# A change to a kernel

A Trainium2 kernel in raw Bass. Each change is traced through the code before it is run; then its result is given, and at the end why.

## The inputs

From the reference program:

~~~python
kernel_name = 'mk_adj_ffn_d1_adj_r2_54eb05'
~~~

The reference program's inputs, by name, type and shape:

~~~text
x: float32 [1354, 256]
adj: float32 [1354, 1354]
L0_gnn_Wq: float32 [256, 2048]
L0_gnn_Wk: float32 [256, 2048]
L0_gnn_Wv: float32 [256, 2048]
L0_gnn_Wout: float32 [2048, 256]
L0_ffn_Wg: float32 [256, 8]
L0_ffn_bg: float32 [8]
L0_ffn_W1: float32 [8, 256, 1024]
L0_ffn_b1: float32 [8, 1024]
L0_ffn_W2: float32 [8, 1024, 256]
L0_ffn_b2: float32 [8, 256]
~~~

## The kernel

This version passes the check below.

~~~python
from contextlib import ExitStack
import concourse.bass as bass
from concourse import mybir
ALU = mybir.AluOpType
ACT = mybir.ActivationFunctionType
AX = mybir.AxisListType
F32 = mybir.dt.float32
F16 = mybir.dt.float16
I32 = mybir.dt.int32
U32 = mybir.dt.uint32
P = 128
N = 1354
D = 256
H = 8
E = 8
FF = 1024
DT = D // P
FT = FF // P
T = (N + P - 1) // P
TAIL = N - (T - 1) * P
TP = T // 2
NP = T * P
BLOCKS = (2 * N + E * (P - 1)) // P
WIN = N // 8 + 2
PAD = 16
QW = PAD + NP
CH = [(0, 512), (512, 512), (1024, N - 1024)]
PG = [(0, 4), (4, 4), (8, T - 8)]
GROUPS = 15
EPS = 1e-5
S_X = 2.0 ** 8
S_W = 2.0 ** 9
S_Q = 2.0 ** 5
S_V = 2.0 ** 8
S_P = 2.0 ** 12
S_H = 2.0 ** 6
S_LOGIT = S_Q * S_Q * 16.0
S_ACC = S_P * S_V
MASKED = -1.0e6 * S_LOGIT
class Map:
    def __init__(self, arena):
        self.arena, self.at = arena, 0
    def take(self, cols, dt):
        size = 4 if dt in (F32, I32, U32) else 2
        view = self.arena[:, self.at // 2:(self.at + cols * size) // 2]
        self.at += cols * size
        return view if dt == F16 else view.bitcast(dt)
def build(nc, x, adj, Wq, Wk, Wv, Wout, Wg, bg, W1, b1, W2, b2, out, w_split, xs, ys):
    with ExitStack() as ctx:
        def sb(name, shape, dt):
            return ctx.enter_context(nc.sbuf_tensor(name, shape, dt))
        def sem(name):
            return ctx.enter_context(nc.semaphore(name))
        ARENA = 198528 // 2
        arena = sb("arena", [P, ARENA], F16)
        acc = sb("acc", [P, T, D], F32)
        ident = sb("ident", [P, P], F32)
        ident16 = sb("ident16", [P, P], F16)
        wscale = sb("wscale", [P, 1], F32)
        zero = sb("zero", [P, 1], F32)
        b1T = sb("b1T", [P, E * FT], F32)
        sums = sb("sums", [P, T], F32)
        rowmax = sb("rowmax", [P, T], F32)
        chunkmax = sb("chunkmax", [P, 4], F32)
        shift = sb("shift", [P, 1], F32)
        recip = sb("recip", [P, 1], F32)
        norm = sb("norm", [P, 1], F32)
        stats = sb("stats", [P, T, 6], F32)
        meanvar = sb("meanvar", [P, T, 2], F32)
        std = sb("std", [P, T], F32)
        rstd = sb("rstd", [P, T], F32)
        m = Map(arena)
        wqkv = [m.take(2 * DT * H * D, F16).rearrange("p (s f n) -> p s f n", s=2, f=DT) for _ in range(3)]
        wv_s, wk_s, wq_s = wqkv
        xnT = m.take(2 * DT * NP, F16).rearrange("p (s f n) -> p s f n", s=2, f=DT)
        vT = m.take(2 * DT * QW, F16).rearrange("p (s f n) -> p s f n", s=2, f=DT)
        kT = m.take(2 * DT * QW, F16).rearrange("p (s f n) -> p s f n", s=2, f=DT)
        at_q = m.at
        qT = m.take(2 * DT * QW, F16).rearrange("p (s f n) -> p s f n", s=2, f=DT)
        m2 = Map(arena)
        m2.at = at_q
        xn = m2.take(T * D, F32).rearrange("p (t d) -> p t d", d=D)
        vo = m.take(2 * T * D, F16).rearrange("p (s t d) -> p s t d", s=2, d=D)
        wo_s = m.take(2 * DT * D, F16).rearrange("p (s f n) -> p s f n", s=2, f=DT)
        wo_in = m.take(DT * D, F32).rearrange("p (f n) -> p f n", f=DT)
        bias = m.take(T * N, F32).rearrange("p (t n) -> p t n", n=N)
        logits = m.take(N, F32)
        prob = m.take(NP, F32)
        probT = m.take(2 * NP, F16).rearrange("p (s n) -> p s n", s=2)
        stage = m.take(3 * 1024, F32).rearrange("p (s n) -> p s n", s=3)
        assert m.at <= 2 * ARENA, m.at
        split_out = stage[:, 2, :].bitcast(F16).rearrange("p (s n) -> p s n", s=2)
        b1rows = logits[0:E * FT, 0:P]
        masked = stage[:, 0:2, :].rearrange("p s n -> p (s n)")[:, 0:N]
        f = Map(arena)
        we = f.take(E * 8192, F16).rearrange("p (e n) -> p e n", e=E)
        w1_s = [we[:, :, 2048 * s:2048 * (s + 1)].rearrange("p e (f n) -> p e f n", f=DT) for s in range(2)]
        w2_s = [we[:, :, 4096 + 2048 * s:4096 + 2048 * (s + 1)].rearrange("p e (f n) -> p e f n", f=FT)
                for s in range(2)]
        f_xb = f.take(2 * BLOCKS * D, F16)
        xb = f_xb.bitcast(F32).rearrange("p (j d) -> p j d", d=D)
        ynsp = we[:, E - 1, 0:T * 2 * D].rearrange("p (t s d) -> p t s d", s=2, d=D)
        yn = f.take(T * D, F32).rearrange("p (t d) -> p t d", d=D)
        b2bc = f.take(E * D, F32).rearrange("p (e d) -> p e d", d=D)
        hid = f.take(FF, F32)
        hT = f.take(2 * FF, F16).rearrange("p (s f n) -> p s f n", s=2, f=FT)
        xT = f.take(2 * D, F16).rearrange("p (s f n) -> p s f n", s=2, f=DT)
        wg_sb = f.take(DT * E, F32).rearrange("p (f e) -> p f e", f=DT)
        bgbc = f.take(E, F32)
        glog = f.take(T * E, F32).rearrange("p (t e) -> p t e", e=E)
        top8 = f.take(T * E, F32).rearrange("p (t e) -> p t e", e=E)
        idx8 = f.take(T * E, U32).rearrange("p (t e) -> p t e", e=E)
        idxf = f.take(T * E, F32).rearrange("p (t e) -> p t e", e=E)
        one1 = f.take(T * E, F32).rearrange("p (t e) -> p t e", e=E)
        one2 = f.take(T * E, F32).rearrange("p (t e) -> p t e", e=E)
        chosen = f.take((T + 1) * E, F32).rearrange("p (t e) -> p t e", e=E)
        rowok = f.take((T + 1) * E, F32).rearrange("p (t e) -> p t e", e=E)
        slot_e = f.take(T * E, F32).rearrange("p (t e) -> p t e", e=E)
        pick = f.take(T * E, F32).rearrange("p (t e) -> p t e", e=E)
        slotf = f.take(2 * T, F32).rearrange("p (k t) -> p k t", k=2)
        slot = f.take(2 * T, U32).rearrange("p (k t) -> p k t", k=2)
        gate = f.take(2 * T, F32).rearrange("p (k t) -> p k t", k=2)
        gap = f.take(T, F32)
        expgap = f.take(T, F32)
        den = f.take(T, F32)
        countsi = f.take(E, I32)
        padi = f.take(E, I32)
        padf = f.take(E, F32)
        ends = f.take(E, F32)
        base = f.take(E, F32)
        onesr = f.take(E, F32)
        iota_i = f.take(E, I32)
        iota_f = f.take(E, F32)
        jb_i = f.take(BLOCKS, I32)
        jb_f = f.take(BLOCKS, F32)
        jcmp = f.take(BLOCKS * E, F32).rearrange("p (j e) -> p j e", e=E)
        jexp = f.take(BLOCKS, F32)
        block_expert = f.take(BLOCKS, I32)
        tri = f.take(P, F32)
        ones = f.take(P, F32)
        assert f.at <= 2 * ARENA, f.at
        g = Map(arena)
        back = g.take(2 * T * D, F32).rearrange("p (k t d) -> p k t d", k=2, d=D)
        xb16 = f_xb.rearrange("p (j n) -> p j n", n=2 * D)
        ynT = xb.rearrange("p j d -> p (j d)")[:, 0:DT * NP].rearrange("p (f n) -> p f n", f=DT)
        ps = ctx.enter_context(nc.psum_tensor("ps", [P, 8, 512], F32))
        flat = ps[:, :, :].rearrange("p b n -> p (b n)")
        S_BANK, T_BANK, O_BANK = 0, 3, 6
        xt_bank = ps[:, 0, 0:D].bitcast(F16)
        X_BANK, H_BANK, Y_BANK = 0, 1, 3
        names = """consts_ready x_tail_zero x_loaded b1_loaded stats_done meanvar_done var_done std_done rstd_done
            xn_ready xT_done xT_hi xT_lo acc_scaled b1_done b1_ready w_loaded0 w_loaded1 w_loaded2 w_hi w_lo
            masks_made masks_scaled masks_ready pads_ready prob_zero xs_zeroed
            wo_free wo_loaded wo_hi wo_ready proj_done proj_hi proj_lo
            qk_done logits_done chunkmax_done rowmax_ready shift_ready exp_done t_done p_hi p_lo av_done recip_ready norm_ready acc_done
            stage_free piece_loaded0 piece_loaded1 piece_hi piece_scaled piece_split piece_stored
            x1_ready stats2_done meanvar2_done var2_done std2_done rstd2_done yn_ready base_ready ynT_done ynT_ready ynsp_hi ynsp_lo
            gate_in gate_done glog_ready top8_ready idx_ready idxf_ready gap_ready expgap_ready den_ready gate1_ready
            gate_ready onehot_ready chosen_sum chosen_ready rank_done countsi_ready padi_ready padf_ready ends_ready
            base_e_ready slot_e_ready pick_ready slotf_ready slot_ready jcmp_ready jexp_ready jmin_ready block_expert_ready route_consts
            b2_loaded scattered experts_ready ex_T ex_x ex_h gelu_done ex_h_hi ex_h_lo ex_o ys_ready
            ys_stored mix1 out_ready out_stored""".split()
        s = {n: sem(n) for n in names}
        expert_loaded = [sem(f"expert_loaded{e}") for e in range(E)]
        XB = [(0, 1), (1, BLOCKS)]
        xb_in = [sem(f"xb_in{k}") for k in range(len(XB))]
        gathered = [sem(f"gathered{t}") for t in range(T)]
        def head_start(h):
            return 169 * h + h // 4, PAD - (2 * h - 8 * (h // 4))
        assert N // 8 == 169 and N % 8 == 2
        PAIR = [0, 2, 4]
        def pair(k):
            b = PAIR[k % 3]
            return ps[:, b:b + 2, :].rearrange("p b (j n) -> p (b j) n", j=2)
        def group_io(k, part, c0):
            if 8 <= k < 11:
                a, n = PG[k - 8]
                return vo[:, part, a:a + n, :], pair(k)[:, 0:n, :], S_V / (S_Q * S_W)
            buf = vT if k < 4 else kT if k < 8 else qT
            q = k % 4 if k < 8 else k - 11
            rows = buf[:, part, q // 2, bass.ds(c0, 8 * WIN)].rearrange("p (t b) -> p b t", b=8)
            return rows[:, 4 * (q % 2):4 * (q % 2) + 4, :], pair(k)[:, :, 0:WIN], S_Q / (S_X * S_W)
        def col(buf, t):
            return buf[:, bass.ds(t, 1)]
        def sl(buf, t):
            return buf[:, bass.ds(t, 1), :].rearrange("p t n -> p (t n)")
        W1r = W1.rearrange("e k n -> (e k) n")
        W2r = W2.rearrange("e k n -> (e k) n")
        ADJ = [(0, 1), (1, 5), (5, T - 1), (T - 1, T)]
        adj_in = [sem(f"adj_in{k}") for k in range(len(ADJ))]
        block = ctx.enter_context(nc.Block())
        @block.sync
        def _(sp):
            sp.wait_ge(s["x_tail_zero"], 1)
            sp.dma_start(acc[:, 0:T - 1, :], x[0:(T - 1) * P, :].rearrange("(t p) d -> p t d", p=P)).then_inc(s["x_loaded"], 16)
            sp.dma_start(acc[0:TAIL, T - 1, :], x[(T - 1) * P:N, :]).then_inc(s["x_loaded"], 16)
            sp.dma_start(b1rows, b1.rearrange("e (f p) -> (e f) p", p=P)).then_inc(s["b1_loaded"], 16)
            c = 0
            for w in (Wv, Wk, Wq):
                for ft in range(DT):
                    for half in range(2):
                        if c >= 3:
                            sp.wait_ge(s["w_lo"], c - 2)
                        sp.dma_start(stage[:, c % 3, :], w[ft * P:(ft + 1) * P, half * 1024:(half + 1) * 1024]
                                     ).then_inc(s[f"w_loaded{c % 3}"], 16)
                        c += 1
            sp.wait_ge(s["prob_zero"], 1)
            for j in range(0, BLOCKS, 5):
                k = min(5, BLOCKS - j)
                sp.dma_start(xs[j * P:(j + k) * P, :].rearrange("(j p) d -> p j d", p=P),
                             prob[:, 0:k * D].bitcast(F16).rearrange("p (j d) -> p j d", d=2 * D)).then_inc(s["xs_zeroed"], 16)
            with sp.Fori(0, H) as h:
                sp.wait_ge(s["wo_free"], h + 1)
                sp.dma_start(wo_in, Wout[bass.ds(h * D, D), :].rearrange("(f p) n -> p f n", p=P)).then_inc(s["wo_loaded"], 16)
                for q in range(4):
                    sp.wait_ge(s["stage_free"], h * 4 + q + 1)
                    if q < 2:
                        src = W1r[bass.ds(h * D + q * P, P), :]
                        dst = stage[:, q % 2, :]
                    else:
                        src = W2r[bass.ds(h * FF + (q - 2) * 512, 512), :].rearrange("(f p) n -> p f n", p=P)
                        dst = stage[:, q % 2, :].rearrange("p (f n) -> p f n", n=D)
                    sp.dma_start(dst, src).then_inc(s[f"piece_loaded{q % 2}"], 16)
            sp.wait_ge(s["piece_stored"], 16 * 4 * E)
            sp.wait_ge(s["proj_done"], GROUPS * H)
            for e in range(E):
                if e == 4:
                    sp.wait_ge(s["acc_done"], T * H)
                    sp.dma_start(wg_sb, Wg.rearrange("(f p) e -> p f e", p=P)).then_inc(s["gate_in"], 16)
                    sp.dma_start(bgbc, bg.partition_broadcast(P)).then_inc(s["gate_in"], 16)
                    sp.dma_start(b2bc, b2.partition_broadcast(P)).then_inc(s["b2_loaded"], 16)
                if e == E - 1:
                    sp.wait_ge(s["scattered"], 16 * 2 * T)
                sp.dma_start(we[:, e, :].rearrange("p (k n) -> p k n", k=4), w_split[e * P:(e + 1) * P, :, :]).then_inc(expert_loaded[e], 16)
            for e in range(E):
                sp.wait_ge(expert_loaded[e], 16)
                sp.sem_inc(s["experts_ready"], 1)
            with sp.Fori(0, BLOCKS) as j:
                sp.wait_ge(s["ys_ready"], j + 1)
                sp.dma_start(ys[bass.ds(j * P, P), :], xb[:, bass.ds(j, 1), :].rearrange("p j d -> p (j d)")).then_inc(s["ys_stored"], 16)
            with sp.Fori(0, T - 1) as t:
                sp.wait_ge(s["out_ready"], t + 1)
                sp.dma_start(out[bass.ds(t * P, P), :], acc[:, bass.ds(t, 1), :].rearrange("p t d -> p (t d)")).then_inc(s["out_stored"], 16)
            sp.wait_ge(s["out_ready"], T)
            sp.dma_start(out[(T - 1) * P:N, :], acc[0:TAIL, T - 1, :]).then_inc(s["out_stored"], 16)
            sp.wait_ge(s["out_stored"], 16 * T)
        @block.gpsimd
        def _(pool):
            gp = nc.gpsimd
            gp.memset(ident[:], 0.0).then_inc(s["consts_ready"], 1)
            pool.wait_ge(s["consts_ready"], 1)
            gp.affine_select(out=ident[:], in_=ident[:], compare_op=ALU.not_equal, fill=1.0, base=0,
                             pattern=[[-1, P]], channel_multiplier=1).then_inc(s["consts_ready"], 1)
            pool.wait_ge(s["consts_ready"], 2)
            gp.tensor_scalar(ident16[:], ident[:], 1.0, None, ALU.mult).then_inc(s["consts_ready"], 1)
            gp.memset(wscale[:], S_W).then_inc(s["consts_ready"], 1)
            gp.memset(zero[:], 0.0).then_inc(s["consts_ready"], 1)
            gp.memset(prob, 0.0).then_inc(s["prob_zero"], 1)
            gp.memset(bias[:, T - 1, :], 0.0).then_inc(s["masks_made"], 1)
            for k, (a, b) in enumerate(ADJ):
                if k < len(ADJ) - 1:
                    gp.dma_start(bias[:, a:b, :], adj[a * P:b * P, :].rearrange("(t p) n -> p t n", p=P)).then_inc(adj_in[k], 16)
                else:
                    pool.wait_ge(s["masks_made"], 1)
                    gp.dma_start(bias[0:TAIL, a, :], adj[a * P:N, :]).then_inc(adj_in[k], 16)
            pool.wait_ge(s["w_lo"], 12)
            for k, (a, b) in enumerate(ADJ):
                pool.wait_ge(adj_in[k], 16)
                for t in range(a, b):
                    row = bias[:, t, :]
                    gp.tensor_scalar(masked, row, 0.0, MASKED, ALU.is_equal, ALU.mult).then_inc(s["masks_made"], 1)
                    pool.wait_ge(s["masks_made"], t + 2)
                    gp.tensor_scalar(row, row, 2.0 * S_LOGIT, None, ALU.mult).then_inc(s["masks_scaled"], 1)
                    pool.wait_ge(s["masks_scaled"], t + 1)
                    gp.tensor_tensor(row, row, masked, ALU.add).then_inc(s["masks_ready"], 1)
                    pool.wait_ge(s["masks_ready"], t + 1)
            pool.wait_ge(s["consts_ready"], 5)
            gp.memset(chunkmax[:, 3:4], 0.0).then_inc(s["stage_free"], 2)
            with pool.Fori(0, E) as e:
                for q in range(4):
                    n = e * 4 + q
                    src = stage[:, q % 2, :]
                    pool.wait_ge(s[f"piece_loaded{q % 2}"], 32 * e + 16 * (q // 2) + 16)
                    gp.tensor_tensor(src, src, wscale[:].to_broadcast([P, 1024]), ALU.mult).then_inc(s["piece_scaled"], 1)
                    pool.wait_ge(s["piece_scaled"], n + 1)
                    pool.wait_ge(s["piece_stored"], 16 * n)
                    gp.tensor_tensor(split_out[:, 0, :], src, zero[:].to_broadcast([P, 1024]), ALU.add).then_inc(s["piece_hi"], 1)
                    pool.wait_ge(s["piece_hi"], n + 1)
                    gp.tensor_tensor(split_out[:, 1, :], src, split_out[:, 0, :], ALU.subtract).then_inc(s["stage_free"], 1)
                    pool.wait_ge(s["stage_free"], n + 3)
                    a, c = 2 * (q // 2), (q % 2) * 1024
                    dst = w_split[bass.ds(e * P, P), a:a + 2, c:c + 1024]
                    gp.dma_start(dst, split_out).then_inc(s["piece_stored"], 16)
            pool.wait_ge(s["acc_done"], T * H)
            pool.wait_ge(s["piece_stored"], 16 * 4 * E)
            gp.memset(chosen, 0.0).then_inc(s["route_consts"], 1)
            gp.memset(rowok, 1.0).then_inc(s["route_consts"], 1)
            gp.memset(tri, 1.0).then_inc(s["route_consts"], 1)
            gp.memset(ones, 1.0).then_inc(s["route_consts"], 1)
            gp.memset(onesr, 1.0).then_inc(s["route_consts"], 1)
            gp.iota(iota_i, pattern=[[1, E]], base=0, channel_multiplier=0).then_inc(s["route_consts"], 1)
            gp.iota(jb_i, pattern=[[P, BLOCKS]], base=0, channel_multiplier=0).then_inc(s["route_consts"], 1)
            pool.wait_ge(s["route_consts"], 7)
            gp.affine_select(out=rowok, in_=rowok, compare_op=ALU.is_ge, fill=0.0, base=N - 1,
                             pattern=[[-P, T + 1], [0, E]], channel_multiplier=-1).then_inc(s["route_consts"], 1)
            gp.affine_select(out=tri, in_=tri, compare_op=ALU.is_ge, fill=0.0, base=-1,
                             pattern=[[1, P]], channel_multiplier=-1).then_inc(s["route_consts"], 1)
            pool.wait_ge(s["xs_zeroed"], 16 * ((BLOCKS + 4) // 5))
            pool.wait_ge(s["slot_ready"], 1)
            pool.wait_ge(s["ynsp_lo"], 1)
            for k in range(2):
                for t in range(T):
                    rows = P if t < T - 1 else TAIL
                    gp.indirect_dma_start(xs[:, :], bass.IndirectOffsetOnAxis(ap=slot[0:rows, k, t:t + 1], axis=0),
                                          ynsp[0:rows, t, :, :].rearrange("p s d -> p (s d)"), None).then_inc(s["scattered"], 16)
            pool.wait_ge(s["scattered"], 16 * 2 * T)
            pool.wait_ge(s["ynT_done"], TP + 1)
            pool.wait_ge(s["gate_done"], 1)
            for k, (a, b) in enumerate(XB):
                gp.dma_start(xb16[:, a:b, :], xs[a * P:b * P, :].rearrange("(j p) d -> p j d", p=P)).then_inc(xb_in[k], 16)
            pool.wait_ge(s["ys_stored"], 16 * BLOCKS)
            pool.wait_ge(s["ex_o"], BLOCKS)
            for t in range(T):
                for k in range(2):
                    rows = P if t < T - 1 else TAIL
                    gp.indirect_dma_start(back[0:rows, k, t, :], None, ys[:, :],
                                          bass.IndirectOffsetOnAxis(ap=slot[0:rows, k, t:t + 1], axis=0)).then_inc(gathered[t], 16)
        @block.scalar
        def _(act):
            A = nc.scalar
            def copy(dst, src, scale):
                return A.activation(dst, src, ACT.Copy, scale=scale)
            act.wait_ge(s["var_done"], 1)
            A.activation(std[:], std[:], ACT.Sqrt).then_inc(s["std_done"], 1)
            for k in range(TP + 1):
                w = 2 * P if k < TP else P
                act.wait_ge(s["xT_done"], k + 1)
                copy(xnT[:, 0, :, 2 * P * k:2 * P * k + w], ps[:, k, 0:2 * w].rearrange("p (f n) -> p f n", f=DT), S_X
                     ).then_inc(s["xT_hi"], 1)
            for c in range(12):
                act.wait_ge(s[f"w_loaded{c % 3}"], 16 * (c // 3 + 1))
                copy(wqkv[c // 4][:, 0, (c // 2) % 2, (c % 2) * 1024:(c % 2 + 1) * 1024], stage[:, c % 3, :], S_W).then_inc(s["w_hi"], 1)
            def probs(h, t):
                i = h * T + t
                act.wait_ge(s["shift_ready"], i + 1)
                act.wait_ge(s["xs_zeroed"], 16 * ((BLOCKS + 4) // 5))
                A.activation(prob[:, 0:N], logits, ACT.Exp, bias=shift[:], scale=1.0 / S_LOGIT,
                             accum_out=col(sums, t)).then_inc(s["exp_done"], 1)
            def probs_hi(i):
                for g_, (c0, k) in enumerate(PG):
                    act.wait_ge(s["t_done"], 3 * i + g_ + 1)
                    copy(probT[:, 0, c0 * P:(c0 + k) * P], ps[:, T_BANK + g_, 0:k * P], S_P).then_inc(s["p_hi"], 1)
            with act.Fori(0, H) as h:
                _, c0 = head_start(h)
                act.wait_ge(s["wo_loaded"], 16 * h + 16)
                copy(wo_s[:, 0, :, :], wo_in, S_W).then_inc(s["wo_hi"], 1)
                for k in range(GROUPS):
                    act.wait_ge(s["proj_done"], GROUPS * h + k + 1)
                    dst, src, scale = group_io(k, 0, c0)
                    copy(dst, src, scale).then_inc(s["proj_hi"], 1)
                probs(h, 0)
                with act.Fori(0, T - 1) as t:
                    i = h * T + t
                    probs_hi(i)
                    probs(h, t + 1)
                probs_hi(h * T + T - 1)
            act.wait_ge(s["var2_done"], 1)
            A.activation(std[:], std[:], ACT.Sqrt).then_inc(s["std2_done"], 1)
            for k in range(TP + 1):
                w = 2 * P if k < TP else P
                act.wait_ge(s["ynT_done"], k + 1)
                A.activation(ynT[:, :, 2 * P * k:2 * P * k + w], ps[:, k, 0:2 * w].rearrange("p (f n) -> p f n", f=DT),
                             ACT.Copy).then_inc(s["ynT_ready"], 1)
            act.wait_ge(s["gap_ready"], 1)
            A.activation(expgap, gap, ACT.Exp).then_inc(s["expgap_ready"], 1)
            act.wait_ge(s["block_expert_ready"], 1)
            with act.Fori(0, BLOCKS) as j:
                e = A.value_load(block_expert[0:1, bass.ds(j, 1)], min_val=0, max_val=E - 1)
                for ft in range(FT):
                    if ft % 4 == 0:
                        act.wait_ge(s["ex_h"], 2 * j + ft // 4 + 1)
                        act.wait_ge(s["ex_h_lo"], 2 * j + ft // 4 + 1)
                    last = A.activation(hid[:, ft * P:(ft + 1) * P], flat[:, 512 * H_BANK + ft * P:512 * H_BANK + (ft + 1) * P],
                                        ACT.Gelu, bias=b1T[:, bass.ds(e * FT + ft, 1)], scale=1.0 / (S_X * S_W))
                    if ft % 4 == 3:
                        last.then_inc(s["gelu_done"], 1)
        @block.vector
        def _(dve):
            V = nc.vector
            def layernorm(tag, dst, eps_sem):
                with dve.Fori(0, T) as t:
                    V.bn_stats(sl(stats, t), sl(acc, t)).then_inc(s["stats%s_done" % tag], 1)
                dve.wait_ge(s["stats%s_done" % tag], T)
                for t in range(T):
                    V.bn_aggr(meanvar[:, t, :], stats[:, t, :]).then_inc(s["meanvar%s_done" % tag], 1)
                dve.wait_ge(s["meanvar%s_done" % tag], T)
                V.tensor_scalar(std[:], meanvar[:, :, 1], EPS, None, ALU.add).then_inc(s["var%s_done" % tag], 1)
                dve.wait_ge(s["std%s_done" % tag], 1)
                V.reciprocal(rstd[:], std[:]).then_inc(s["rstd%s_done" % tag], 1)
                dve.wait_ge(s["rstd%s_done" % tag], 1)
                with dve.Fori(0, T) as t:
                    mean = meanvar[:, bass.ds(t, 1), 0:1].rearrange("p t k -> p (t k)")
                    V.tensor_scalar(sl(dst, t), sl(acc, t), mean, col(rstd, t), ALU.subtract, ALU.mult).then_inc(eps_sem, 1)
            V.memset(acc[:, T - 1, :], 0.0).then_inc(s["x_tail_zero"], 1)
            dve.wait_ge(s["x_loaded"], 32)
            layernorm("", xn, s["xn_ready"])
            dve.wait_ge(s["xn_ready"], T)
            V.tensor_scalar(acc[:, :, :], acc[:, :, :], S_ACC, None, ALU.mult).then_inc(s["acc_scaled"], 1)
            for k in range(TP + 1):
                w = 2 * P if k < TP else P
                dve.wait_ge(s["xT_hi"], k + 1)
                V.scalar_tensor_tensor(xnT[:, 1, :, 2 * P * k:2 * P * k + w], ps[:, k, 0:2 * w].rearrange("p (f n) -> p f n", f=DT),
                                       S_X, xnT[:, 0, :, 2 * P * k:2 * P * k + w], ALU.mult, ALU.subtract).then_inc(s["xT_lo"], 1)
            dve.wait_ge(s["b1_done"], 1)
            V.tensor_copy(b1T[:], ps[:, 6, 0:E * FT]).then_inc(s["b1_ready"], 1)
            V.memset(qT[:, :, :, PAD + N - 8:QW], 0.0).then_inc(s["pads_ready"], 1)
            V.memset(vT[:, :, :, PAD + N - 8:QW], 0.0).then_inc(s["pads_ready"], 1)
            for c in range(12):
                w = wqkv[c // 4][:, :, (c // 2) % 2, (c % 2) * 1024:(c % 2 + 1) * 1024]
                dve.wait_ge(s["w_hi"], c + 1)
                last = V.scalar_tensor_tensor(w[:, 1, :], stage[:, c % 3, :], S_W, w[:, 0, :], ALU.mult, ALU.subtract)
                last.then_inc(s["w_lo"], 1)
            V.memset(chunkmax[:, 2:3], 0.0).then_inc(s["wo_free"], 1)
            def row_logits(h, t, c):
                i = h * T + t
                c0, w = CH[c]
                dve.wait_ge(s["qk_done"], 3 * i + c + 1)
                if c == 0:
                    dve.wait_ge(s["masks_ready"], t + 1)
                V.tensor_tensor(logits[:, c0:c0 + w], ps[:, S_BANK + c, 0:w],
                                bias[:, bass.ds(t, 1), c0:c0 + w].rearrange("p t n -> p (t n)"), ALU.add).then_inc(s["logits_done"], 1)
            def row_max(h, t, c):
                c0, w = CH[c]
                dve.wait_ge(s["logits_done"], 3 * (h * T + t) + c + 1)
                V.tensor_reduce(chunkmax[:, c:c + 1], logits[:, c0:c0 + w], AX.X, ALU.max).then_inc(s["chunkmax_done"], 1)
            def row_shift(h, t):
                i = h * T + t
                dve.wait_ge(s["chunkmax_done"], 3 * i + 3)
                V.tensor_reduce(col(rowmax, t), chunkmax[:, 0:3], AX.X, ALU.max).then_inc(s["rowmax_ready"], 1)
                dve.wait_ge(s["rowmax_ready"], i + 1)
                V.tensor_scalar(shift[:], col(rowmax, t), -1.0 / S_LOGIT, None, ALU.mult).then_inc(s["shift_ready"], 1)
            def probs_lo(i, g_):
                c0, k = PG[g_]
                dve.wait_ge(s["p_hi"], 3 * i + g_ + 1)
                V.scalar_tensor_tensor(probT[:, 1, c0 * P:(c0 + k) * P], ps[:, T_BANK + g_, 0:k * P], S_P,
                                       probT[:, 0, c0 * P:(c0 + k) * P], ALU.mult, ALU.subtract).then_inc(s["p_lo"], 1)
            def gather_rows(h, t):
                i = h * T + t
                V.reciprocal(recip[:], col(sums, t)).then_inc(s["recip_ready"], 1)
                dve.wait_ge(s["recip_ready"], i + 1)
                V.scalar_tensor_tensor(norm[:], col(rowmax, t), 0.5 * MASKED, recip[:], ALU.is_gt, ALU.mult).then_inc(s["norm_ready"], 1)
                dve.wait_ge(s["norm_ready"], i + 1)
                dve.wait_ge(s["av_done"], i + 1)
                V.scalar_tensor_tensor(sl(acc, t), ps[:, O_BANK, 0:D], norm[:], sl(acc, t), ALU.mult, ALU.add).then_inc(s["acc_done"], 1)
            with dve.Fori(0, H) as h:
                _, c0 = head_start(h)
                dve.wait_ge(s["wo_hi"], h + 1)
                V.scalar_tensor_tensor(wo_s[:, 1, :, :], wo_in, S_W, wo_s[:, 0, :, :], ALU.mult, ALU.subtract).then_inc(s["wo_free"], 1)
                for k in range(GROUPS):
                    dve.wait_ge(s["proj_hi"], GROUPS * h + k + 1)
                    hi, src, scale = group_io(k, 0, c0)
                    lo, _, _ = group_io(k, 1, c0)
                    V.scalar_tensor_tensor(lo, src, scale, hi, ALU.mult, ALU.subtract).then_inc(s["proj_lo"], 1)
                for c in range(3):
                    row_logits(h, 0, c)
                    row_max(h, 0, c)
                row_shift(h, 0)
                with dve.Fori(0, T - 1) as t:
                    i = h * T + t
                    dve.wait_ge(s["exp_done"], i + 1)
                    row_logits(h, t + 1, 0)
                    row_logits(h, t + 1, 1)
                    row_max(h, t + 1, 0)
                    row_max(h, t + 1, 1)
                    for g_ in range(3):
                        probs_lo(i, g_)
                    row_logits(h, t + 1, 2)
                    row_max(h, t + 1, 2)
                    row_shift(h, t + 1)
                    gather_rows(h, t)
                for g_ in range(3):
                    probs_lo(h * T + T - 1, g_)
                gather_rows(h, T - 1)
            dve.wait_ge(s["acc_done"], T * H)
            dve.wait_ge(s["acc_scaled"], 1)
            V.tensor_scalar(acc[:, :, :], acc[:, :, :], 1.0 / S_ACC, None, ALU.mult).then_inc(s["x1_ready"], 1)
            dve.wait_ge(s["x1_ready"], 1)
            layernorm("2", yn, s["yn_ready"])
            dve.wait_ge(s["yn_ready"], T)
            V.tensor_tensor(acc[:, :, :], acc[:, :, :], yn, ALU.add).then_inc(s["base_ready"], 1)
            V.tensor_scalar(ynsp[:, :, 0, :], yn, S_X, None, ALU.mult).then_inc(s["ynsp_hi"], 1)
            dve.wait_ge(s["ynsp_hi"], 1)
            V.scalar_tensor_tensor(ynsp[:, :, 1, :], yn, S_X, ynsp[:, :, 0, :], ALU.mult, ALU.subtract).then_inc(s["ynsp_lo"], 1)
            dve.wait_ge(s["gate_in"], 32)
            dve.wait_ge(s["gate_done"], 1)
            V.tensor_tensor(glog, ps[:, 6, 0:T * E].rearrange("p (t e) -> p t e", e=E),
                            bgbc.unsqueeze(1).to_broadcast([P, T, E]), ALU.add).then_inc(s["glog_ready"], 1)
            dve.wait_ge(s["glog_ready"], 1)
            for t in range(T):
                V.max(top8[:, t, :], glog[:, t, :]).then_inc(s["top8_ready"], 1)
            dve.wait_ge(s["top8_ready"], T)
            V.tensor_tensor(gap, top8[:, :, 1], top8[:, :, 0], ALU.subtract).then_inc(s["gap_ready"], 1)
            for t in range(T):
                V.max_index(idx8[:, t, :], top8[:, t, :], glog[:, t, :]).then_inc(s["idx_ready"], 1)
            dve.wait_ge(s["idx_ready"], T)
            V.tensor_copy(idxf, idx8).then_inc(s["idxf_ready"], 1)
            dve.wait_ge(s["route_consts"], 9)
            V.tensor_copy(iota_f, iota_i).then_inc(s["idxf_ready"], 1)
            V.tensor_copy(jb_f, jb_i).then_inc(s["idxf_ready"], 1)
            dve.wait_ge(s["idxf_ready"], 3)
            for k, one in enumerate((one1, one2)):
                V.tensor_tensor(one, iota_f.unsqueeze(1).to_broadcast([P, T, E]), idxf[:, :, k:k + 1].to_broadcast([P, T, E]),
                                ALU.is_equal).then_inc(s["onehot_ready"], 1)
            dve.wait_ge(s["onehot_ready"], 2)
            V.tensor_tensor(chosen[:, 0:T, :], one1, one2, ALU.add).then_inc(s["chosen_sum"], 1)
            dve.wait_ge(s["chosen_sum"], 1)
            V.tensor_tensor(chosen, chosen, rowok, ALU.mult).then_inc(s["chosen_ready"], 1)
            dve.wait_ge(s["expgap_ready"], 1)
            V.tensor_scalar(den, expgap, 1.0, None, ALU.add).then_inc(s["den_ready"], 1)
            dve.wait_ge(s["den_ready"], 1)
            V.reciprocal(gate[:, 0, :], den).then_inc(s["gate1_ready"], 1)
            dve.wait_ge(s["gate1_ready"], 1)
            V.tensor_tensor(gate[:, 1, :], expgap, gate[:, 0, :], ALU.mult).then_inc(s["gate_ready"], 1)
            rank = ps[:, 7, 0:(T + 1) * E].rearrange("p (t e) -> p t e", e=E)
            dve.wait_ge(s["rank_done"], 1)
            V.tensor_scalar(countsi, rank[:, T, :], float(P - 1), None, ALU.add).then_inc(s["countsi_ready"], 1)
            dve.wait_ge(s["countsi_ready"], 1)
            V.tensor_scalar(padi, countsi, -P, None, ALU.bitwise_and).then_inc(s["padi_ready"], 1)
            dve.wait_ge(s["padi_ready"], 1)
            V.tensor_copy(padf, padi).then_inc(s["padf_ready"], 1)
            dve.wait_ge(s["padf_ready"], 1)
            V.tensor_tensor_scan(ends, onesr, padf, 0.0, ALU.mult, ALU.add).then_inc(s["ends_ready"], 1)
            dve.wait_ge(s["ends_ready"], 1)
            V.tensor_tensor(base, ends, padf, ALU.subtract).then_inc(s["base_e_ready"], 1)
            dve.wait_ge(s["base_e_ready"], 1)
            V.tensor_tensor(slot_e, rank[:, 0:T, :], base.unsqueeze(1).to_broadcast([P, T, E]), ALU.add).then_inc(s["slot_e_ready"], 1)
            dve.wait_ge(s["slot_e_ready"], 1)
            for k, one in enumerate((one1, one2)):
                V.tensor_tensor(pick, one, slot_e, ALU.mult).then_inc(s["pick_ready"], 1)
                dve.wait_ge(s["pick_ready"], k + 1)
                V.tensor_reduce(slotf[:, k, :], pick, AX.X, ALU.add).then_inc(s["slotf_ready"], 1)
                dve.wait_ge(s["slotf_ready"], k + 1)
            V.tensor_copy(slot, slotf).then_inc(s["slot_ready"], 1)
            V.tensor_tensor(jcmp[0:1, :, :], jb_f[0:1, :].unsqueeze(2).to_broadcast([1, BLOCKS, E]),
                            ends[0:1, :].unsqueeze(1).to_broadcast([1, BLOCKS, E]), ALU.is_ge).then_inc(s["jcmp_ready"], 1)
            dve.wait_ge(s["jcmp_ready"], 1)
            V.tensor_reduce(jexp[0:1, :], jcmp[0:1, :, :], AX.X, ALU.add).then_inc(s["jexp_ready"], 1)
            dve.wait_ge(s["jexp_ready"], 1)
            V.tensor_scalar(block_expert[0:1, :], jexp[0:1, :], float(E - 1), None, ALU.min).then_inc(s["block_expert_ready"], 1)
            dve.wait_ge(s["block_expert_ready"], 1)
            def x_parts(j):
                dve.wait_ge(s["ex_T"], j + 1)
                V.tensor_copy(xT.rearrange("p s f n -> p (s f n)"), xt_bank).then_inc(s["ex_x"], 1)
            def h_parts(j):
                for half in range(2):
                    src = hid[:, 512 * half:512 * (half + 1)]
                    hi, lo = (hT[:, k, 4 * half:4 * half + 4, :].rearrange("p f n -> p (f n)") for k in range(2))
                    dve.wait_ge(s["gelu_done"], 2 * j + half + 1)
                    V.tensor_scalar(hi, src, S_H, None, ALU.mult).then_inc(s["ex_h_hi"], 1)
                    dve.wait_ge(s["ex_h_hi"], 2 * j + half + 1)
                    V.scalar_tensor_tensor(lo, src, S_H, hi, ALU.mult, ALU.subtract).then_inc(s["ex_h_lo"], 1)
            def y_rows(j):
                e = V.value_load(block_expert[0:1, bass.ds(j, 1)], min_val=0, max_val=E - 1)
                dve.wait_ge(s["ex_o"], j + 1)
                V.scalar_tensor_tensor(sl(xb, j), ps[:, Y_BANK, 0:D], 1.0 / (S_H * S_W), sl(b2bc, e),
                                       ALU.mult, ALU.add).then_inc(s["ys_ready"], 1)
            V.memset(chunkmax[:, 0:1], 0.0).then_inc(s["ex_h_lo"], 2)
            dve.wait_ge(s["b2_loaded"], 16)
            x_parts(0)
            x_parts(1)
            h_parts(0)
            with dve.Fori(1, BLOCKS - 1) as j:
                x_parts(j + 1)
                y_rows(j - 1)
                h_parts(j)
            y_rows(BLOCKS - 2)
            h_parts(BLOCKS - 1)
            y_rows(BLOCKS - 1)
            for t in range(T):
                rows = P if t < T - 1 else TAIL
                dve.wait_ge(gathered[t], 32)
                V.scalar_tensor_tensor(acc[0:rows, t, :], back[0:rows, 0, t, :], gate[0:rows, 0, t:t + 1], acc[0:rows, t, :],
                                       ALU.mult, ALU.add).then_inc(s["mix1"], 1)
                dve.wait_ge(s["mix1"], t + 1)
                V.scalar_tensor_tensor(acc[0:rows, t, :], back[0:rows, 1, t, :], gate[0:rows, 1, t:t + 1], acc[0:rows, t, :],
                                       ALU.mult, ALU.add).then_inc(s["out_ready"], 1)
        @block.tensor
        def _(pe):
            M = nc.tensor
            def three(dst, lhs, rhs, start, stop):
                for n, (a, b) in enumerate(((0, 0), (1, 0), (0, 1))):
                    last = M.matmul(dst, lhs(a), rhs(b), start=start and n == 0, stop=stop and n == 2)
                return last
            def transposed(src, ready, done):
                for k in range(TP + 1):
                    tiles = 2 if k < TP else 1
                    for j in range(tiles):
                        pe.wait_ge(ready, 2 * k + j + 1)
                        for ft in range(DT):
                            last = M.transpose(ps[:, k, (ft * tiles + j) * P:(ft * tiles + j + 1) * P],
                                               src[:, 2 * k + j, ft * P:(ft + 1) * P], ident[:])
                    last.then_inc(done, 1)
            pe.wait_ge(s["consts_ready"], 3)
            transposed(xn, s["xn_ready"], s["xT_done"])
            pe.wait_ge(s["b1_loaded"], 16)
            M.transpose(ps[:, 6, 0:E * FT], b1rows, ident[0:E * FT, 0:E * FT]).then_inc(s["b1_done"], 1)
            def project(h, k, w, dst_dt, half, t0):
                if k >= 3:
                    pe.wait_ge(s["proj_lo"], GROUPS * h + k - 2)
                dst = pair(k)
                for j in range(4):
                    b = 4 * half + j
                    for ft in range(DT):
                        last = three(dst[:, j, 0:WIN], lambda a: w[:, a, ft, b * D + dst_dt * P:b * D + (dst_dt + 1) * P],
                                     lambda c: xnT[:, c, ft, bass.ds(t0, WIN)], ft == 0, ft == DT - 1)
                last.then_inc(s["proj_done"], 1)
            def project_out(h, k):
                pe.wait_ge(s["proj_lo"], GROUPS * h + k - 2)
                dst = pair(k)
                c0, n = PG[k - 8]
                for j in range(n):
                    at = PAD + (c0 + j) * P
                    for ft in range(DT):
                        last = three(dst[:, j, 0:D], lambda a: vT[:, a, ft, at:at + P], lambda c: wo_s[:, c, ft, :],
                                     ft == 0, ft == DT - 1)
                last.then_inc(s["proj_done"], 1)
            def scores(h, t, c, first=False):
                c0, w = CH[c]
                if not first:
                    pe.wait_ge(s["logits_done"], 3 * (h * T + t) + c - 2)
                at = t * P + PAD
                for ft in range(DT):
                    last = three(ps[:, S_BANK + c, 0:w], lambda a: qT[:, a, ft, bass.ds(at, P)] if not first else qT[:, a, ft, PAD:PAD + P],
                                 lambda b: kT[:, b, ft, PAD + c0:PAD + c0 + w], ft == 0, ft == DT - 1)
                last.then_inc(s["qk_done"], 1)
            def transposes(h, t, g_):
                i = h * T + t
                if g_ == 0:
                    pe.wait_ge(s["exp_done"], i + 1)
                c0, n = PG[g_]
                for j in range(n):
                    last = M.transpose(ps[:, T_BANK + g_, j * P:(j + 1) * P], prob[:, (c0 + j) * P:(c0 + j + 1) * P], ident[:])
                last.then_inc(s["t_done"], 1)
            def attend(h, t):
                i = h * T + t
                pe.wait_ge(s["acc_done"], i)
                for g_, (c0, n) in enumerate(PG):
                    pe.wait_ge(s["p_lo"], 3 * i + g_ + 1)
                    for c in range(c0, c0 + n):
                        k = P if c < T - 1 else TAIL
                        last = three(ps[:, O_BANK, 0:D], lambda a: probT[0:k, a, c * P:(c + 1) * P],
                                     lambda b: vo[0:k, b, c, :], c == 0, c == T - 1)
                last.then_inc(s["av_done"], 1)
            pe.wait_ge(s["xT_lo"], TP + 1)
            pe.wait_ge(s["b1_ready"], 1)
            pe.wait_ge(s["pads_ready"], 2)
            with pe.Fori(0, H) as h:
                t0, _ = head_start(h)
                for n, w in ((0, wv_s), (4, wk_s)):
                    pe.wait_ge(s["w_lo"], n + 4)
                    for k in range(4):
                        project(h, n + k, w, k // 2, k % 2, t0)
                pe.wait_ge(s["wo_free"], h + 2)
                for k in range(8, 11):
                    project_out(h, k)
                pe.wait_ge(s["w_lo"], 12)
                for k in range(4):
                    project(h, 11 + k, wq_s, k // 2, k % 2, t0)
                pe.wait_ge(s["proj_lo"], GROUPS * h + GROUPS)
                for c in range(3):
                    scores(h, 0, c, first=True)
                with pe.Fori(0, T - 1) as t:
                    scores(h, t + 1, 0)
                    scores(h, t + 1, 1)
                    for g_ in range(3):
                        transposes(h, t, g_)
                    scores(h, t + 1, 2)
                    attend(h, t)
                for g_ in range(3):
                    transposes(h, T - 1, g_)
                attend(h, T - 1)
            pe.wait_ge(s["acc_done"], T * H)
            transposed(yn, s["yn_ready"], s["ynT_done"])
            pe.wait_ge(s["gate_in"], 32)
            pe.wait_ge(s["ynT_ready"], TP + 1)
            for t in range(T):
                for ft in range(DT):
                    last = M.matmul(ps[:, 6, t * E:(t + 1) * E], ynT[:, ft, t * P:(t + 1) * P], wg_sb[:, ft, :],
                                    start=ft == 0, stop=ft == DT - 1)
            last.then_inc(s["gate_done"], 1)
            pe.wait_ge(s["route_consts"], 9)
            pe.wait_ge(s["chosen_ready"], 1)
            rank = ps[:, 7, 0:(T + 1) * E].rearrange("p (t e) -> p t e", e=E)
            M.matmul(rank, ones, chosen[:, T:T + 1, :].to_broadcast([P, T + 1, E]), start=True, stop=False)
            for t in range(T):
                M.matmul(rank[:, t + 1:T + 1, :], ones, chosen[:, t:t + 1, :].to_broadcast([P, T - t, E]),
                         start=False, stop=False, skip_group_check=True)
            last = M.matmul(rank, tri, chosen, start=False, stop=True)
            last.then_inc(s["rank_done"], 1)
            def block_T(j):
                if not isinstance(j, int) or j > 0:
                    pe.wait_ge(s["ex_x"], j)
                for q in range(2 * DT):
                    last = M.transpose(xt_bank[:, q * P:(q + 1) * P],
                                       xb16[:, bass.ds(j, 1), q * P:(q + 1) * P].rearrange("p j n -> p (j n)"), ident16[:])
                last.then_inc(s["ex_T"], 1)
            def block_H(j, e):
                pe.wait_ge(s["experts_ready"], e + 1)
                pe.wait_ge(s["ex_x"], j + 1)
                for half in range(2):
                    if not isinstance(j, int) or j > 0:
                        pe.wait_ge(s["gelu_done"], 2 * j - 1 + half)
                    for ft in range(4 * half, 4 * half + 4):
                        for k in range(DT):
                            last = three(flat[:, 512 * H_BANK + ft * P:512 * H_BANK + (ft + 1) * P],
                                         lambda a: w1_s[a][:, bass.ds(e, 1), k, ft * P:(ft + 1) * P].rearrange("p e n -> p (e n)"),
                                         lambda b: xT[:, b, k, :], k == 0, k == DT - 1)
                    last.then_inc(s["ex_h"], 1)
            def block_O(j, e):
                if not isinstance(j, int) or j > 0:
                    pe.wait_ge(s["ys_ready"], j)
                for ft in range(FT):
                    if ft % 4 == 0:
                        pe.wait_ge(s["ex_h_lo"], 2 * j + ft // 4 + 3)
                    last = three(ps[:, Y_BANK, 0:D], lambda a: hT[:, a, ft, :],
                                 lambda b: w2_s[b][:, bass.ds(e, 1), ft, :].rearrange("p e n -> p (e n)"), ft == 0, ft == FT - 1)
                last.then_inc(s["ex_o"], 1)
            def expert(j):
                return M.value_load(block_expert[0:1, bass.ds(j, 1)], min_val=0, max_val=E - 1)
            pe.wait_ge(s["block_expert_ready"], 1)
            pe.wait_ge(xb_in[0], 16)
            block_T(0)
            block_H(0, expert(0))
            for q in xb_in[1:]:
                pe.wait_ge(q, 16)
            block_T(1)
            with pe.Fori(1, BLOCKS - 1) as j:
                block_H(j, expert(j))
                block_T(j + 1)
                block_O(j - 1, expert(j - 1))
            block_H(BLOCKS - 1, expert(BLOCKS - 1))
            block_O(BLOCKS - 2, expert(BLOCKS - 2))
            block_O(BLOCKS - 1, expert(BLOCKS - 1))
_INS = ["x", "adj", "L0_gnn_Wq", "L0_gnn_Wk", "L0_gnn_Wv", "L0_gnn_Wout", "L0_ffn_Wg", "L0_ffn_bg",
        "L0_ffn_W1", "L0_ffn_b1", "L0_ffn_W2", "L0_ffn_b2"]
def kernel(**inputs):
    import numpy as _np
    import concourse.bacc as _bacc
    from concourse import mybir as _mybir
    from concourse.bass_utils import run_bass_kernel_spmd as _run
    nc = _bacc.Bacc("TRN2", target_bir_lowering=False, num_devices=1)
    arrays, args = {}, []
    for name in _INS:
        a = _np.ascontiguousarray(inputs[name])
        arrays[f"in_{name}_dram"] = a
        args.append(nc.dram_tensor(f"in_{name}_dram", a.shape, _mybir.dt.from_np(a.dtype), kind="ExternalInput").ap())
    args.append(nc.dram_tensor("out_0_dram", (N, D), F32, kind="ExternalOutput").ap())
    args.append(nc.dram_tensor("w_split_dram", (E * P, 4, 2048), F16, kind="Internal").ap())
    args.append(nc.dram_tensor("xs_dram", (BLOCKS * P, 2 * D), F16, kind="Internal").ap())
    args.append(nc.dram_tensor("ys_dram", (BLOCKS * P, D), F32, kind="Internal").ap())
    build(nc, *args)
    r = _run(nc, [arrays], core_ids=[0])
    return r.results[0]["out_0_dram"]
~~~

## The check

Each version is built for the chip and then run in the instruction-level simulator with its race detector on. The run must end, and the outputs must be finite and agree with the reference within bounds. A version can fail by a data race, a semaphore race, a deadlock, NaN or inf, wrong values, a read of memory that it has not written, or a refusal by the build. The simulator fills memory that was never written with NaN and refuses most reads of bytes that still belong to an earlier tile.

## Change 1, to the kernel above

~~~diff
--- before.py
+++ after.py
@@ -149,7 +149,7 @@
         xt_bank = ps[:, 0, 0:D].bitcast(F16)
         X_BANK, H_BANK, Y_BANK = 0, 1, 3
         names = """consts_ready x_tail_zero x_loaded b1_loaded stats_done meanvar_done var_done std_done rstd_done
-            xn_ready xT_done xT_hi xT_lo acc_scaled b1_done b1_ready w_loaded0 w_loaded1 w_loaded2 w_hi w_lo
+            xn_ready xT_done xT_hi xT_lo b1_done b1_ready w_loaded0 w_loaded1 w_loaded2 w_hi w_lo
             masks_made masks_scaled masks_ready pads_ready prob_zero xs_zeroed
             wo_free wo_loaded wo_hi wo_ready proj_done proj_hi proj_lo
             qk_done logits_done chunkmax_done rowmax_ready shift_ready exp_done t_done p_hi p_lo av_done recip_ready norm_ready acc_done
@@ -221,11 +221,11 @@
                         src = W2r[bass.ds(h * FF + (q - 2) * 512, 512), :].rearrange("(f p) n -> p f n", p=P)
                         dst = stage[:, q % 2, :].rearrange("p (f n) -> p f n", n=D)
                     sp.dma_start(dst, src).then_inc(s[f"piece_loaded{q % 2}"], 16)
-            sp.wait_ge(s["piece_stored"], 16 * 4 * E)
+            sp.wait_ge(s["piece_stored"], 16 * (4 * E + 1))
             sp.wait_ge(s["proj_done"], GROUPS * H)
             for e in range(E):
                 if e == 4:
-                    sp.wait_ge(s["acc_done"], T * H)
+                    sp.wait_ge(s["acc_done"], T * H + 1)
                     sp.dma_start(wg_sb, Wg.rearrange("(f p) e -> p f e", p=P)).then_inc(s["gate_in"], 16)
                     sp.dma_start(bgbc, bg.partition_broadcast(P)).then_inc(s["gate_in"], 16)
                     sp.dma_start(b2bc, b2.partition_broadcast(P)).then_inc(s["b2_loaded"], 16)
@@ -275,6 +275,7 @@
                     gp.tensor_tensor(row, row, masked, ALU.add).then_inc(s["masks_ready"], 1)
                     pool.wait_ge(s["masks_ready"], t + 1)
             pool.wait_ge(s["consts_ready"], 5)
+            gp.memset(chunkmax[:, 2:3], 0.0).then_inc(s["piece_stored"], 16)
             gp.memset(chunkmax[:, 3:4], 0.0).then_inc(s["stage_free"], 2)
             with pool.Fori(0, E) as e:
                 for q in range(4):
@@ -283,7 +284,7 @@
                     pool.wait_ge(s[f"piece_loaded{q % 2}"], 32 * e + 16 * (q // 2) + 16)
                     gp.tensor_tensor(src, src, wscale[:].to_broadcast([P, 1024]), ALU.mult).then_inc(s["piece_scaled"], 1)
                     pool.wait_ge(s["piece_scaled"], n + 1)
-                    pool.wait_ge(s["piece_stored"], 16 * n)
+                    pool.wait_ge(s["piece_stored"], 16 * n + 16)
                     gp.tensor_tensor(split_out[:, 0, :], src, zero[:].to_broadcast([P, 1024]), ALU.add).then_inc(s["piece_hi"], 1)
                     pool.wait_ge(s["piece_hi"], n + 1)
                     gp.tensor_tensor(split_out[:, 1, :], src, split_out[:, 0, :], ALU.subtract).then_inc(s["stage_free"], 1)
@@ -291,8 +292,8 @@
                     a, c = 2 * (q // 2), (q % 2) * 1024
                     dst = w_split[bass.ds(e * P, P), a:a + 2, c:c + 1024]
                     gp.dma_start(dst, split_out).then_inc(s["piece_stored"], 16)
-            pool.wait_ge(s["acc_done"], T * H)
-            pool.wait_ge(s["piece_stored"], 16 * 4 * E)
+            pool.wait_ge(s["acc_done"], T * H + 1)
+            pool.wait_ge(s["piece_stored"], 16 * (4 * E + 1))
             gp.memset(chosen, 0.0).then_inc(s["route_consts"], 1)
             gp.memset(rowok, 1.0).then_inc(s["route_consts"], 1)
             gp.memset(tri, 1.0).then_inc(s["route_consts"], 1)
@@ -405,7 +406,7 @@
             dve.wait_ge(s["x_loaded"], 32)
             layernorm("", xn, s["xn_ready"])
             dve.wait_ge(s["xn_ready"], T)
-            V.tensor_scalar(acc[:, :, :], acc[:, :, :], S_ACC, None, ALU.mult).then_inc(s["acc_scaled"], 1)
+            V.tensor_scalar(acc[:, :, :], acc[:, :, :], S_ACC, None, ALU.mult).then_inc(s["acc_done"], 1)
             for k in range(TP + 1):
                 w = 2 * P if k < TP else P
                 dve.wait_ge(s["xT_hi"], k + 1)
@@ -481,8 +482,7 @@
                 for g_ in range(3):
                     probs_lo(h * T + T - 1, g_)
                 gather_rows(h, T - 1)
-            dve.wait_ge(s["acc_done"], T * H)
-            dve.wait_ge(s["acc_scaled"], 1)
+            dve.wait_ge(s["acc_done"], T * H + 1)
             V.tensor_scalar(acc[:, :, :], acc[:, :, :], 1.0 / S_ACC, None, ALU.mult).then_inc(s["x1_ready"], 1)
             dve.wait_ge(s["x1_ready"], 1)
             layernorm("2", yn, s["yn_ready"])
@@ -643,7 +643,7 @@
                 last.then_inc(s["t_done"], 1)
             def attend(h, t):
                 i = h * T + t
-                pe.wait_ge(s["acc_done"], i)
+                pe.wait_ge(s["acc_done"], i + 1)
                 for g_, (c0, n) in enumerate(PG):
                     pe.wait_ge(s["p_lo"], 3 * i + g_ + 1)
                     for c in range(c0, c0 + n):
@@ -679,7 +679,7 @@
                 for g_ in range(3):
                     transposes(h, T - 1, g_)
                 attend(h, T - 1)
-            pe.wait_ge(s["acc_done"], T * H)
+            pe.wait_ge(s["acc_done"], T * H + 1)
             transposed(yn, s["yn_ready"], s["ynT_done"])
             pe.wait_ge(s["gate_in"], 32)
             pe.wait_ge(s["ynT_ready"], TP + 1)
~~~

### Trace

1. Hunks in order.
 - Names: `acc_scaled` is removed.
 - sync: the `piece_stored` wait goes from 16·32 = 512 to 16·33 = 528; the `acc_done` wait at `e == 4` goes from 88 to 89 (T = 11, H = 8).
 - gpsimd: a new `gp.memset(chunkmax[:, 2:3], 0.0).then_inc(s["piece_stored"], 16)` before the column 3 memset; the loop wait goes from `16 * n` to `16 * n + 16`; the tail waits become 89 and 528.
 - vector: the scaling of `acc` now increments `acc_done`; the two end waits become one, `T * H + 1`.
 - tensor: `attend` waits `i + 1`; the wait before `transposed(yn, ...)` becomes 89.

2. The removed name. `acc_scaled` had one increment (the scaling `V.tensor_scalar`) and one wait (before `x1_ready`). Both lines are rewritten, and no other printed line names it, so no lookup in `s` fails.

3. Count of `acc_done`. Increments come from one scaling and from `gather_rows`, 11 per head over 8 heads, so 1 + 88 = 89. All are on the vector engine. Does each `attend` wait mean the right thing?
 - i = 0: the wait is 1, met by the scaling alone. No earlier `gather_rows` is needed.
 - i = 40: the wait is 41, which is the scaling plus gathers 0 to 39. The last of these has read `O_BANK`, so PE may overwrite the bank.
 - i = 87: the wait is 88, which is the scaling plus gathers 0 to 86.
 
 Gather i waits `av_done` ≥ i + 1, and that `attend` waited for the previous `acc_done` values, so the increments form a chain. No later increment can stand in for an earlier one. This also puts the scaling's completion before the first `gather_rows` update of `acc`. The final waits of 89 in sync, gpsimd, vector and tensor need every increment.

4. Could `acc_done` cycle? The scaling waits only for `xn_ready`, ahead of any head. `attend(0, 0)` needs it and the scaling needs nothing from `attend`. No cycle.

5. Count of `piece_stored`. The memset gives 16, then 32 stores give 16 each, so 528.
 - n = 0: wait 16, met by the memset. No store is in flight, so 16 cannot come from a store.
 - n = 1: wait 32, the memset plus store 0.
 - n = 16: wait 272, the memset plus stores 0 to 15.
 - n = 31: wait 512, the memset plus stores 0 to 30.
 
 Store n is issued after wait 16n + 16 in the same iteration, so only one store is in flight, and partial engine increments of a later store cannot fill a wait for an earlier one. The totals of 528 match on sync and gpsimd.

6. A semaphore that starts a DMA stream at 16. The Trainium skill's page "DMA: Bandwidth & Descriptors" says a DMA semaphore should be dedicated and be 0 at first DMA use, with waits on multiples of 16. Here an engine instruction raises `piece_stored` to 16 before the first store, which departs from that advice. Arithmetically the waits stay multiples of 16 and the memset's increment is known complete before the first store. No printed line shows the build refusing it; this stays a small doubt.

7. The new instruction writes memory, not only a semaphore. Which other accesses touch `chunkmax[:, 2:3]`? Three do:
 - vector: `V.memset(chunkmax[:, 2:3], 0.0).then_inc(s["wo_free"], 1)` after the twelve weight splits.
 - vector: `row_max` with c = 2, `V.tensor_reduce(chunkmax[:, c:c + 1], ...)`.
 - vector: `row_shift`, reading `chunkmax[:, 0:3]`.
 
 The older Pool memset touches column 3, which none of these does. The operand itself, an SBUF [128, 1] fp32 column, is legal on Pool.

8. Is the vector memset ordered before the Pool memset? Pool waits, on the way: `w_lo` ≥ 12, each `adj_in`, its own `masks_made`, `masks_scaled` and `masks_ready`, and `consts_ready` ≥ 5. The twelfth `w_lo` is incremented by the split that stands before the vector memset. The vector memset increments only `wo_free`, which Pool never waits on. So Pool knows the split is complete, not the memset behind it. The opposite order has no wait either: nothing ahead of the vector memset comes from the new Pool instruction. In time the Pool memset lies after 33 mask operations, so it will most likely be much later, but no semaphore says so.

9. Is the Pool memset ordered against the first head's maxima? `row_logits(0, 0, 0)` waits `masks_ready` ≥ 1, which Pool gives after its first mask tile. The other ten tiles and the new memset follow that increment. So `row_max(0, 0, 2)` and `row_shift(0, 0)` have only `masks_ready` ≥ 1 from Pool, and the memset is not covered.
 For the following rows: t = 5 waits `masks_ready` ≥ 6; t = 10 waits ≥ 11, whose increment still precedes the memset on Pool. The memset raises `piece_stored`, and vector does not wait on `piece_stored` at all.

10. Does another path carry the memset to vector? `stage_free` ≥ 1 lets sync load expert pieces in the head loop. Sync's head loop also waits `wo_free` ≥ h + 1 and loads `wo_in`; scalar waits `wo_loaded` and vector waits `wo_hi`. For h = 0 the `wo_in` load precedes the `stage_free` waits in sync's program, so vector's first head does not depend on Pool's memset. From h = 1 the chain through sync's four piece issues does reach back to `stage_free`, but the first head's eleven rows are already exposed.

11. Consequence. A Pool zero in column 2 can land between `row_max` for c = 2 and the reduction in `row_shift`, replacing a chunk maximum. Softmax is shift-invariant, so values may even survive often, yet the accesses are unordered write against write and write against read. "Trainium Architecture — The Big Picture" states that engines are independent processors ordered only through semaphores, and calls such unsynced access a real hazard. The race detector has overlapping bytes on 128 partitions, two engines, and no path between them.

12. Ranking. The renumbering of `acc_done` and `piece_stored` closes on every trip, with no cycle and no early wait. The mixed use of `piece_stored` is a slight risk of another refusal. The missing order on column 2 of `chunkmax`, first with the vector memset and then with the first head's maxima, holds on every schedule. The forecast is a data race report between gpsimd and vector on `chunkmax`.

Verdict before the run: it fails with a data race (chance of passing: 4 in 100).

### Result

The version failed with a data race.

~~~text
RaceCondition: Single-core race (core 0)
WRITE(chunkmax) without proper synchronization with prior op READ(chunkmax) which is DVE instruction #205, but this WRITE is only synchronized with DVE instructions through #58.
Prior Instruction I-1371 : DVE TensorReduce out=[dt.float32@rowmax_set:R[DVE_tmp_1374][[11, 128], [1, 1]]] in=[dt.float32@chunkmax_set:[[4, 128], [1, 3]]] op=AluOpType.max axis=AxisListType.X  update:S[rowmax_ready]++1
Current Instruction I-313 :  PL Memset out=[dt.float32@chunkmax_set+2:[[4, 128], [1, 1]]] mode=Const constant=0  update:S[piece_stored]+=16
~~~

## Trying a fix

Steps 8 and 9 found it. I-313 is the new Pool memset of column 2; I-1371, DVE #205, is `row_shift` reading columns 0 to 2, while Pool is synchronized only through #58. The repair moves the memset to Pool's column 3 and orders both memsets there.

~~~diff
--- before.py
+++ after.py
@@ -276,5 +276,6 @@
                     pool.wait_ge(s["masks_ready"], t + 1)
             pool.wait_ge(s["consts_ready"], 5)
-            gp.memset(chunkmax[:, 2:3], 0.0).then_inc(s["piece_stored"], 16)
+            gp.memset(chunkmax[:, 3:4], 0.0).then_inc(s["piece_stored"], 16)
+            pool.wait_ge(s["piece_stored"], 16)
             gp.memset(chunkmax[:, 3:4], 0.0).then_inc(s["stage_free"], 2)
             with pool.Fori(0, E) as e:
~~~

Vector's accesses to `chunkmax` stay in columns 0 to 2, so nothing on that engine meets column 3. The added wait orders the two Pool writes and is met by the first alone, since every store is issued later, so it cannot deadlock. The counts of 528 and 89 stay as they were. The remaining risk is `piece_stored`, raised first by an engine and then by DMAs, which the first failure may have hidden; it is small. Chance of passing: 87 in 100.

The patched version stopped with an error in the simulator.

~~~text
RuntimeError: Attempt to update semaphore #152 piece_stored in software dma but it must start at 0 and instead its value is 16
~~~

### A second try, on top of the first

The first try's race report is gone and a second fault that it hid now shows; that repair kept the faulty increment. The message says that a software DMA, which is one issued on Pool, found `piece_stored` at 16 where it must start at 0. The 16 comes from the memset that change 1 added: an engine instruction raises the semaphore before the store of `split_out`, its first DMA, at n = 0. This is the doubt of step 6. The waits `16 * n + 16` and 528 are sound if the leading 16 comes from a DMA that finds 0. A small DMA of `ident16` into `w_split` supplies it: `consts_ready` 5 covers the source, and store 0, issued after the wait for 16, overwrites the destination. No other printed DMA semaphore is raised by an engine first.

~~~diff
--- before.py
+++ after.py
@@ -276,6 +276,5 @@
                     pool.wait_ge(s["masks_ready"], t + 1)
             pool.wait_ge(s["consts_ready"], 5)
-            gp.memset(chunkmax[:, 3:4], 0.0).then_inc(s["piece_stored"], 16)
-            pool.wait_ge(s["piece_stored"], 16)
+            gp.dma_start(w_split[0:P, 0, 0:P], ident16[:]).then_inc(s["piece_stored"], 16)
             gp.memset(chunkmax[:, 3:4], 0.0).then_inc(s["stage_free"], 2)
             with pool.Fori(0, E) as e:
~~~

All increments of `piece_stored` now come from 33 software DMAs, the first starting at 0, so the totals stay 528. The loop's wait of 16 at n = 0 orders the seed DMA before store 0, which covers its 128 columns of part 0. `ident16` is only read from then on, and no `chunkmax` write remains on Pool but the old one. The new risk is the extra DMA's own form, [128, 128] in fp16 on both sides, and a fault still hidden in `acc_done`; both are small. Chance of passing: 90 in 100.

The patched version passed the check.

The run confirms both cures: the race and the refusal are gone, though the patched version was not run on a chip. The memset on the shared column is deleted, and a DMA supplies the leading 16, so no order is loosened. Both renumberings stay. The price is one extra transfer of `ident16` into `w_split`, whose bytes store 0 overwrites. No other printed place needs mending.

## Why change 1 failed

An instruction attached to a semaphore increment still writes its destination, and two engines that touch the same bytes, where at least one writes them, need an order between them made by semaphore waits. Before the change Pool's memset wrote only `chunkmax[:, 3:4]`, which vector never touches. A chip could be harmed: the Trainium skill's architecture overview calls unsynced concurrent access to the same memory a real hazard.

The second fault has its own rule. The Trainium skill's page "DMA: Bandwidth & Descriptors" asks for a dedicated semaphore that is 0 at its first DMA use, and the simulator enforces that start value for Pool's DMAs. Before the change the stores alone raised `piece_stored`, so the first of them found 0. Whether a chip would be harmed by the start at 16 was not run.

The trace in hindsight. Steps 7, 8 and 9 decided the first result, and the forecast of a data race on `chunkmax` was borne out. Step 8's pair with the vector memset is not the reported one, but it was just as unordered; the patched version removes both by deleting the Pool memset.

Step 6 deserved more weight than a small doubt. The build did accept the mixed use, but the run with only the race mended was refused in the simulator for exactly that start value. Correct arithmetic of the waits does not answer a rule about the value before the first DMA.

The recounts hold: 1 + 88 = 89 for `acc_done` and 16·33 = 528 for `piece_stored`. Both stay in the patched version, so the check bears out steps 3, 4 and the order in step 5, with the first 16 now coming from a DMA.

To carry over. When a dummy memset is added only to raise a semaphore, check its destination bytes against every engine that reads or writes them, and give it a scratch column nothing else uses or a wait that orders it. Check the semaphore too: one that counts Pool's DMAs must still be 0 at its first DMA, so a leading credit on it cannot come from an engine instruction before that DMA.
